# A change to a kernel

A Trainium2 kernel in raw Bass. Each change is traced through the code before it is run; then its result is given, and at the end why.

## The inputs

From the reference program:

~~~python
kernel_name = 'mk_conv_seq_d2_conv_nchw192_r2_618e9b'
~~~

The reference program's inputs, by name, type and shape:

~~~text
x: float32 [4, 96, 32, 32]
L0_conv_gamma: float32 [96]
L0_conv_beta: float32 [96]
L0_conv_W_in: float32 [96, 384]
L0_conv_conv_w: float32 [192, 4]
L0_conv_conv_b: float32 [192]
L0_conv_W_xproj: float32 [192, 38]
L0_conv_W_dt: float32 [6, 192]
L0_conv_b_dt: float32 [192]
L0_conv_A_log: float32 [192, 16]
L0_conv_D: float32 [192]
L0_conv_W_out: float32 [192, 96]
L1_conv_bn_gamma: float32 [96]
L1_conv_bn_beta: float32 [96]
L1_conv_qkv_w: float32 [288, 96]
L1_conv_qkv_b: float32 [288]
L1_conv_dm_w: float32 [49, 32, 7, 7]
L1_conv_dm_b: float32 [49]
L1_conv_rel_bias: float32 [49, 6]
L1_conv_proj_w: float32 [96, 96]
L1_conv_proj_b: float32 [96]
L1_conv_c1_w: float32 [384, 96]
L1_conv_c1_b: float32 [384]
L1_conv_c2_w: float32 [96, 384]
L1_conv_c2_b: float32 [96]
~~~

## The kernel

This version passes the check below. Parts that the changes do not touch are left out, as marked.

~~~python
from contextlib import ExitStack
import concourse.bass as bass
from concourse import mybir
import numpy as np
F32 = mybir.dt.float32
BF16 = mybir.dt.bfloat16
ALU = mybir.AluOpType
ACT = mybir.ActivationFunctionType
AX = mybir.AxisListType
B, C, H, W = 4, 96, 32, 32
L = H * W
HALF = L // 2
E_IN, N_ST, RANK, TAPS = 192, 16, 6, 4
PAD = TAPS - 1
E_LO, E_HI = 128, E_IN - 128
PAIR_ROWS = E_HI
# ... lines 17 to 23 stand in the diff
HP = H + 2 * R
IMAGES = B * HEADS
PAIRS = IMAGES // 2
TILES = IMAGES // 4
X4_ROWS = H + 3
DX_ORDER = (R, 0, 1, 2, 4, 5, 6)
# ... lines 30 to 39 left out
def cols(th, n=HALF):
    return slice(th * n, (th + 1) * n)
TILE_ORDER = [("L", 0, 0), ("L", 1, 0), ("H", 0, 0), ("L", 0, 1), ("L", 1, 1), ("H", 0, 1),
              ("L", 2, 0), ("H", 1, 0), ("L", 3, 0), ("L", 2, 1), ("H", 1, 1), ("L", 3, 1)]
N_TILES = len(TILE_ORDER)
UNITS = N_TILES * N_ST
XR_SLOT = (0, 1, 2, 3, 0, 4, 1, 2, 3, 4, 0, 1)
XR_TILES = 5
# ... lines 48 to 57 stand in the diff
    (49, "var", 2, 0), (50, "var", 2, 1), (51, "dt", 4, 0), (52, "dt", 4, 1), (53, "cen", 3, 0), (54, "cen", 3, 1),
    (56, "var", 3, 0), (57, "var", 3, 1), (58, "conv", 6, 0), (62, "conv", 6, 1), (66, "dt", 5, 0), (67, "dt", 5, 1),
    (68, "conv", 7, 0), (72, "conv", 7, 1), (76, "z", 1, 0), (77, "z", 1, 1),
    (79, "xp", 2, 0, 0), (81, "xp", 2, 0, 1), (84, "dt", 6, 0), (85, "dt", 6, 1),
    (86, "z", 2, 0), (87, "z", 2, 1), (88, "conv", 8, 0), (92, "conv", 8, 1), (97, "xp", 3, 0, 0), (99, "xp", 3, 0, 1),
    (101, "dt", 7, 0), (102, "dt", 7, 1), (103, "out", 0, 0), (104, "out", 0, 1), (106, "out", 1, 0),
    (107, "out", 1, 1), (109, "conv", 9, 0), (113, "dt", 8, 0),
    (114, "dt", 8, 1), (115, "conv", 9, 1), (119, "conv", 10, 0), (123, "conv", 10, 1), (128, "xp", 2, 1, 0),
    (130, "xp", 2, 1, 1), (133, "dt", 9, 0), (134, "dt", 9, 1), (135, "conv", 11, 0), (139, "conv", 11, 1),
    (144, "xp", 3, 1, 0), (146, "xp", 3, 1, 1), (149, "dt", 10, 0), (150, "dt", 10, 1), (151, "z", 3, 0),
    (152, "z", 3, 1), (162, "dt", 11, 0), (163, "dt", 11, 1), (166, "z", 4, 0), (167, "z", 4, 1),
# ... lines 69 to 75 stand in the diff
POOL_UNITS = (4, 18, 22, 36, 38, 46, 51, 53, 65, 68, 80, 83, 97, 99, 113, 117, 126, 130, 136, 147, 153, 163, 165, 177,
              181, 185, 189)
B_RING, B_AHEAD, B_LOAD = 2, 4, 4
MID_LAG, LOWEST_LAG = 5, 6
def groups_of(b):
# ... lines 81 to 89 left out
def tile_seqs(t):
    kind, i, d = TILE_ORDER[t]
# ... lines 92 to 94 left out
def mamba(nc, t, x1, early, bn_stats, bc_d):
    with ExitStack() as ctx:
        def sb(name, shape, dt=F32):
            return ctx.enter_context(nc.sbuf_tensor(name, shape, dt))
        def ps(name, shape):
            return ctx.enter_context(nc.psum_tensor(name, shape, F32))
        def sem(name):
            return ctx.enter_context(nc.semaphore(name))
        w_z = sb("w_z", [C, E_IN])
        w_taps = sb("w_taps", [C, TAPS, E_IN])
        w_x = sb("w_x", [128, 2, ROWS])
        w_dt = sb("w_dt", [ROWS, E_IN])
        w_out = sb("w_out", [128, 2, C])
        a_neg = sb("a_neg", [128, 2, N_ST])
        conv_b, b_dt, d_skip = (sb(n, [128, 2]) for n in ("conv_b", "b_dt", "d_skip"))
        norm = sb("norm", [C, 3])
        minus_one = sb("minus_one", [128, 1])
        center = sb("center", [C, 2, C])
# ... lines 113 to 124 stand in the diff
        z = sb("z", [128, L])
        y = sb("y", [128, 3, L])
        dbc = sb("dbc", [ROWS, 4, L])
        st = sb("st", [ROWS - RANK, 4, L], BF16)
        mid = sb("mid", [2 * N_ST, L], BF16)
        c_rep = sb("c_rep", [128, C_RING, L])
        a = sb("a", [128, A_RING, L])
# ... lines 132 to 137 stand in the diff
        loaded = [sem(f"loaded{i}") for i in range(4)]
        set_up = sem("set_up")
        a_exp = sem("a_exp")
        job_done = sem("job_done")
        left_act = sem("left_act")
        left_dve = sem("left_dve")
        squared = sem("squared")
# ... lines 145 to 150 stand in the diff
        st_rest = sem("st_rest")
        st_mid = sem("st_mid")
        st_done = sem("st_done")
        soft_act = sem("soft_act")
        soft = sem("soft")
# ... lines 156 to 159 left out
        spread = sem("spread")
# ... lines 161 to 163 left out
        hc_done = sem("hc_done")
# ... lines 165 to 172 left out
        block = ctx.enter_context(nc.Block())
        def J(*job):
            return JOBS.index(job) + 1
        def bank(*job):
            return f_ps[:, J(*job) % 2, :]
# ... lines 178 to 183 stand in the diff
            return 0 if TILE_ORDER[t][0] == "L" else 1
        @block.sync
        def _(sp):
            def both(column, name):
# ... lines 188 to 201 stand in the diff
                 (w_out[E_HI:128, 1, :], t["W_out"][E_LO:E_IN])] + both(d_skip, "D") +
                [(x1[:, b, :], t["x"][b]) for b in (2, 3)],
            ]
            assert [len(g) for g in groups] == LOADS
            for group, done in zip(groups, loaded):
                for dst, src in group:
                    sp.dma_start(dst, src).then_inc(done, 16)
            for dst, src in early.loads:
                sp.dma_start(dst, src).then_inc(early.loaded, 16)
            def replicate(ring, slot, k, first_row, done):
                kind, i, d = TILE_ORDER[k // N_ST]
# ... lines 213 to 243 left out
        def _(pe):
            def free(n):
                if n > 2:
                    left(pe, n - 2)
            def norm_job(name, b, th):
                n = J(name, b, th)
                free(n)
                if name == "cen":
                    pe.matmul(bank(name, b, th)[0:C, :], center[:, 0, :], x1[:, b, cols(th)], start=True,
# ... lines 253 to 259 stand in the diff
                s = (2 * PAD - j if d else j) + th * HALF
# ... lines 261 to 267 stand in the diff
                else:
                    for part in range(2):
                        mm = pe.matmul(out[E_HI * part:E_HI * part + E_HI, :], w_taps[:, j, E_LO:E_IN],
                                       xn[:, 2 * i + part, s:s + HALF], start=(j == 0), stop=(j == TAPS - 1))
                if j == TAPS - 1:
                    mm.then_inc(job_done, 1)
            def xp_job(b, d, th, part):
                out = bank("xp", b, d, th)[0:ROWS, :]
# ... lines 276 to 285 stand in the diff
            def dt_job(tile, th):
                n = J("dt", tile, th)
# ... lines 288 to 294 stand in the diff
                mm.then_inc(job_done, 1)
            def z_job(g, th):
                n = J("z", g, th)
                free(n)
                tile = group_tiles(g)[0]
                for b, _ in tile_seqs(tile):
                    w = w_z[:, 0:E_LO] if kind_of(tile) == 0 else w_z[:, E_LO:E_IN]
                    mm = pe.matmul(bank("z", g, th)[tile_rows(tile, b), :], w,
                                   xn[:, b, PAD + th * HALF:PAD + th * HALF + HALF], start=True, stop=True)
                mm.then_inc(job_done, 1)
            def out_job(b, th, part):
# ... lines 306 to 315 left out
                mm = pe.matmul(out[0:C, :], w_out[rows, kind_of(tile), :], y[rows, g % 3, cols(th)],
                               start=(part == 0), stop=(part == 1))
                if part == 1:
                    mm.then_inc(job_done, 1)
# ... lines 320 to 331 left out
                    if name == "out" and at == k:
                        out_job(*job, 0)
                    if name == "out" and at + 1 == k and groups_of(job[0])[1] != LAST_GROUP:
                        out_job(*job, 1)
            def spread_b(k):
# ... lines 337 to 347 stand in the diff
                        mm = pe.matmul(bu[rows, k % 2, cols(th)],
                                       pick[:, n:n + 1].to_broadcast([ROWS - RANK, rows.stop - rows.start]),
                                       st[:, seq_slot(b, d), cols(th)], start=True, stop=True)
                mm.then_inc(spread, 1)
            def sum_states(k):
                tile, n = divmod(k, N_ST)
# ... lines 354 to 369 left out
                if n in (SKIP_UNIT, SKIP_UNIT + 1):
                    if tile == 0:
                        pe.wait_ge(d_spread, 2)
                    half = cols(n - SKIP_UNIT)
                    pe.matmul(y_ps[:, half], d_diag[:, kind_of(tile), :], xr_of(tile)[:, half], start=False, stop=False)
                for th in range(2):
                    mm = pe.matmul(y_ps[:, cols(th)], ident[:, :], hc[:, k % HC_RING, cols(th)],
                                   start=(n == 0 and d == 0), stop=(n == N_ST - 1))
                    if k == UNITS - 1:
                        mm.then_inc(summed_last, 1)
# ... lines 380 to 395 stand in the diff
                    xp_job(0, 0, th, part)
            for th in range(2):
                dt_job(0, th)
# ... lines 399 to 405 stand in the diff
                spread_b(k + 1)
                front(k)
                if k >= SUM_LAG:
                    sum_states(k - SUM_LAG)
            for k in range(UNITS - SUM_LAG, UNITS):
# ... lines 411 to 413 left out
        @block.scalar
        def _(act):
            def leave(job, out, src, func=ACT.Identity, **kw):
                act.wait_ge(job_done, J(*job))
                nc.scalar.activation(out, src, func, **kw).then_inc(left_act, 1)
# ... lines 419 to 438 stand in the diff
                if th == 0 and tile in XR_BEFORE:
                    act.wait_ge(summed, N_ST * XR_BEFORE[tile] + SKIP_UNIT + 2)
                leave(("conv", tile, th), xr_of(tile)[:, cols(th)], bank("conv", tile, th),
                      bias=conv_b[:, kind_of(tile):kind_of(tile) + 1])
            def silu(tile):
                left(act, J("conv", tile, 1))
                nc.scalar.activation(xr_of(tile), xr_of(tile), ACT.Silu).then_inc(xr_ready, 1)
            def xp_left(b, d, th):
                slot = seq_slot(b, d)
                if b >= 2 and th == 0:
                    act.wait_ge(c_stored[slot], 16)
                    act.wait_ge(st_done, SEQS.index((b - 2, d)) + 1)
                    act.wait_ge(job_done, J("dt", tile_of("H", 0, d), 1))
                leave(("xp", b, d, th), dbc[:, slot, cols(th)], bank("xp", b, d, th)[0:ROWS, :], ACT.Copy)
# ... lines 453 to 458 stand in the diff
            def middle(b, d):
                slot, i = seq_slot(b, d), SEQS.index((b, d))
# ... lines 461 to 468 stand in the diff
                    if tile:
                        act.wait_ge(soft, 4 * tile)
                    if tile >= 2:
                        act.wait_ge(exp_done, N_ST * (tile - 1))
                act.wait_ge(job_done, J("dt", tile, th))
                nc.scalar.activation(dt[:, tile % 2, cols(th)], bank("dt", tile, th), ACT.Relu,
                                     bias=b_dt[:, kind:kind + 1])
                nc.scalar.activation(t3[:, cols(th)], bank("dt", tile, th), ACT.Abs, bias=b_dt[:, kind:kind + 1])\
                    .then_inc(left_act, 1)
            def softplus(tile):
                left(act, J("dt", tile, 1))
                nc.scalar.activation(t3[:, :], t3[:, :], ACT.Exp, scale=-1.0).then_inc(soft_act, 1)
                act.wait_ge(soft_act, 4 * tile + 1)
                nc.scalar.activation(t4[:, :], t3[:, :], ACT.Ln, bias=1.0).then_inc(soft_act, 1)
                if tile >= 2:
                    act.wait_ge(bu_done, products_before(N_ST * (tile - 1)))
                nc.scalar.activation(u[:, tile % 2, :], t3[:, :], ACT.Identity, bias=1.0).then_inc(soft_act, 1)
                act.wait_ge(soft_act, 4 * tile + 3)
                nc.scalar.activation(u[:, tile % 2, :], u[:, tile % 2, :], ACT.Identity, bias=minus_one[:, 0:1])\
                    .then_inc(soft_act, 1)
            def z_left(g, th):
# ... lines 490 to 492 left out
                if th == 1:
                    left(act, J("z", g, 1))
                    nc.scalar.activation(z[:, :], z[:, :], ACT.Silu).then_inc(z_ready, 1)
# ... lines 496 to 518 left out
            def decay(k):
                if k >= UNITS:
                    return
                tile, n = divmod(k, N_ST)
                if n == 0:
                    act.wait_ge(soft, 4 * tile + 3)
                if k >= A_RING:
                    act.wait_ge(scanned, k - A_RING + 1)
                nc.scalar.activation(a[:, k % A_RING, :], dt[:, tile % 2, :], ACT.Exp,
                                     scale=a_neg[:, kind_of(tile), n:n + 1]).then_inc(exp_done, 1)
            def copy_b(k):
# ... lines 530 to 534 left out
                nc.scalar.activation(bu[:, k % 2, :], b_rep[:, i % B_RING, :], ACT.Copy).then_inc(b_copied, 1)
            def copy_y(k):
                tile, n = divmod(k - SUM_LAG, N_ST)
                if n == 0 and 0 < tile <= N_TILES and TILE_ORDER[tile - 1][2] == 0:
                    g = 3 * ((tile - 1) // 6) + (tile - 1) % 3
                    act.wait_ge(summed, N_ST * tile)
                    if g >= 3:
                        for b, _ in tile_seqs(group_tiles(g - 3)[0]):
                            act.wait_ge(job_done, J("out", b, 1))
                    nc.scalar.activation(y[:, g % 3, :], y_ps[:, :], ACT.Copy).then_inc(y_copied, 1)
            act.wait_ge(loaded[0], 16 * LOADS[0])
            act.wait_ge(set_up, 1)
            nc.scalar.preload_act_table_set("natural_log_exp_and_others")
# ... lines 548 to 602 stand in the diff
            engine.tensor_tensor(t4[:, :], t4[:, :], u[:, tile % 2, :], ALU.subtract).then_inc(soft, 1)
        def soft_more(engine, eng, tile):
            eng.wait_ge(soft, 4 * tile + 1)
            engine.tensor_tensor(t4[:, :], t4[:, :], t3[:, :], ALU.add).then_inc(soft, 1)
        def soft_sum(engine, eng, tile):
            eng.wait_ge(soft, 4 * tile + 2)
# ... lines 609 to 615 stand in the diff
            def front(k):
                for at, name, *job in PLAN:
                    done = DONE_AT[(name, *job)]
                    if name == "xp" and job[2] == 1:
                        if done + 1 == k:
                            rest(nc.gpsimd, pool, SEQS.index(tuple(job[0:2])))
# ... lines 622 to 634 left out
            def read_out(k):
# ... lines 636 to 639 left out
                nc.gpsimd.tensor_tensor(hc[:, k % HC_RING, :], h[:, k % H_RING, :], c_rep[:, k % C_RING, :],
                                        ALU.mult).then_inc(hc_done, 1)
            def b_product(k):
                if k not in POOL_UNITS:
                    return
                i, tile = POOL_UNITS.index(k), k // N_ST
                pool.wait_ge(soft, 4 * (tile + 1))
# ... lines 647 to 652 stand in the diff
                    read_out(k)
                front(k)
        @block.vector
        def _(dve):
            def add_out(b, th):
                dve.wait_ge(job_done, J("out", b, th))
                nc.vector.scalar_tensor_tensor(out=x1[:, b, cols(th)], in0=bank("out", b, th)[0:C, :], scalar=0.5,
                                               in1=x1[:, b, cols(th)], op0=ALU.mult, op1=ALU.add)\
                    .then_inc(left_dve, 1)
            def gate(g):
                dve.wait_ge(summed, N_ST * (group_tiles(g)[1] + 1))
                dve.wait_ge(z_ready, g + 1)
                nc.vector.tensor_tensor(y[:, g % 3, :], y_ps[:, :], z[:, :], ALU.mult).then_inc(gated, 1)
            def times_b(k):
                tile, n = divmod(k, N_ST)
                if n == 0:
                    dve.wait_ge(soft, 4 * (tile + 1))
                dve.wait_ge(spread, products_before(k + 1))
                nc.vector.tensor_tensor(bu[:, k % 2, :], bu[:, k % 2, :], u[:, tile % 2, :], ALU.mult)\
                    .then_inc(bu_done, 1)
            def scan(k):
                d = TILE_ORDER[k // N_ST][2]
                dve.wait_ge(exp_done, k + 1)
                if k in POOL_UNITS:
                    dve.wait_ge(b_copied, POOL_UNITS.index(k) + 1)
# ... lines 678 to 681 left out
                nc.vector.tensor_tensor_scan(
                    scan_order(h[:, k % H_RING, :], d), scan_order(a[:, k % A_RING, :], d),
                    scan_order(bu[:, k % 2, :], d), 0.0, ALU.mult, ALU.add).then_inc(scanned, 1)
            def front(k):
# ... lines 686 to 688 left out
                tile, n = divmod(k - SUM_LAG + 1, N_ST)
                if n == 0 and 0 < tile <= N_TILES and TILE_ORDER[tile - 1][2] == 1:
                    gate(3 * ((tile - 1) // 6) + (tile - 1) % 3)
            for b in range(B):
                nc.vector.memset(xn[:, b, 0:PAD], 0.0)
# ... lines 694 to 721 stand in the diff
                scan(k)
                front(k)
            dve.wait_ge(scanned, UNITS)
            dve.wait_ge(c_in[(UNITS - 1) % C_RING], 16 * c_loads(UNITS - 1))
            dve.wait_ge(summed, UNITS - HC_RING)
            nc.vector.tensor_tensor(hc[:, (UNITS - 1) % HC_RING, :], h[:, (UNITS - 1) % H_RING, :],
                                    c_rep[:, (UNITS - 1) % C_RING, :], ALU.mult).then_inc(hc_last, 1)
# ... lines 729 to 744 left out
def attention(nc, t, x1, early, bn_stats, scratch):
    scores_d, v_d, o_d = scratch
    with ExitStack() as ctx:
        def sb(name, shape, dt=F32):
            return ctx.enter_context(nc.sbuf_tensor(name, shape, dt))
        def ps(name, shape):
            return ctx.enter_context(nc.psum_tensor(name, shape, F32))
        def sem(name):
            return ctx.enter_context(nc.semaphore(name))
# ... lines 754 to 785 left out
        loaded = sem("l1_loaded")
# ... lines 787 to 790 left out
        job_done = sem("g_done")
        left_act = sem("left_act")
# ... lines 793 to 800 left out
        soft = sem("soft")
# ... lines 802 to 819 left out
        def put_image(eng, image):
# ... lines 821 to 823 left out
            if p >= X4_RING // 2:
                eng.wait_ge(scored, 2 * (p - X4_RING // 2) + 2)
# ... lines 826 to 839 left out
        def left(eng, name):
            mine = [n for n in JOB if by_dve(n) == by_dve(name)]
            eng.wait_ge(left_dve if by_dve(name) else left_act, mine.index(name) + 1)
        @block.sync
        def _(sp):
# ... lines 845 to 851 left out
            def load_weights():
                with nc.allow_non_contiguous_dma(reason="small weights"):
                    for dst, src in second:
                        sp.dma_start(dst, src).then_inc(loaded, 16)
# ... lines 856 to 890 left out
            def load_o(b):
                sp.wait_ge(o_stored, 64 * ((HEADS * b + HEADS - 1) // 4 + 1))
                if b:
                    sp.wait_ge(job_done, JOB["mlp", b - 1, 1])
# ... lines 895 to 920 left out
            for b in range(B):
                for th in range(2):
                    left(sp, ("mlp", b, 8 + th))
                    sp.dma_start(t["out"][b][:, cols(th)], x1[:, b, cols(th)]).then_inc(out_s, 16)
# ... lines 925 to 927 left out
        def _(pe):
# ... lines 929 to 931 left out
            def bank(job):
                return g_ps[:, job % G_BANKS, :]
            def bias(m):
# ... lines 935 to 937 left out
                pe.matmul(bank(n)[0:w.stop - w.start, 0:1], qkv_w[:, w], bn_shift[:, :], start=True,
                          stop=True).then_inc(job_done, 1)
            def qkv(b, i):
# ... lines 941 to 944 left out
                pe.matmul(bank(n)[0:w.stop - w.start, :], qkv_s[:, w], x1[:, b, cols(th)], start=True,
                          stop=True).then_inc(job_done, 1)
            def score(p):
                pe.wait_ge(x4_in[p % 3], 16 * 8 * (p // 3 + 1))
                for th in range(2):
# ... lines 950 to 952 left out
                    for n, (w, rows, y0, dx) in enumerate(taps):
# ... lines 954 to 956 left out
                        for i in range(2):
                            out = sc_ps[64 * i:64 * i + 64, th, :].rearrange("p (y x) -> p y x", x=W)
                            mm = pe.matmul(out[:, 0:height, lo:hi], w[:, dx, :],
                                           x4[0:rows, (2 * p + i) % X4_RING, y:y + height, dx + lo - R:dx + hi - R],
                                           start=(n == 0), stop=(n == len(taps) - 1))
                    mm.then_inc(scored, 1)
            def mlp(b, i):
                n = JOB["mlp", b, i]
                free(n)
                if i < 2:
                    if i == 0:
                        pe.wait_ge(o_in, 16 * (b + 1))
                    pe.matmul(bank(n)[0:C, :], proj_w[:, :], o[:, cols(i)], start=True, stop=True)\
                        .then_inc(job_done, 1)
                elif i < 8:
                    m, th = (i - 2) % 3, (i - 2) // 3
                    left(pe, ("mlp", b, th))
                    pe.matmul(bank(n)[:, :], c1_w[:, 128 * m:128 * m + 128], x1[:, b, cols(th)], start=True,
                              stop=True).then_inc(job_done, 1)
                else:
                    th = i - 8
                    left(pe, ("mlp", b, 4 + 3 * th))
                    for m in range(3):
                        mm = pe.matmul(bank(n)[0:C, :], c2_w[:, m, :], up[:, m, cols(th)], start=(m == 0),
                                       stop=(m == 2))
                    mm.then_inc(job_done, 1)
            pe.wait_ge(early.loaded, 16 * len(early.loads))
# ... lines 984 to 988 left out
            pe.wait_ge(loaded, 16 * L1_LOADS)
# ... lines 990 to 998 left out
        def _(act):
            def qkv(b, i):
                n = JOB["qkv", b, i]
                m, th = i // 2, i % 2
                act.wait_ge(job_done, n)
# ... lines 1004 to 1015 left out
                nc.scalar.activation(dst, src, ACT.Identity, bias=qkv_bias[0:rows, m:m + 1],
                                     scale=qkv_scale[0:rows, m:m + 1]).then_inc(left_act, 1)
            def store_scores(p):
                if p == 0:
                    act.wait_ge(rel_ready, 1)
                for th in range(2):
# ... lines 1022 to 1024 left out
                    nc.scalar.activation(sc[:, p % 2, cols(th)], sc_ps[:, th, :], ACT.Identity,
                                         bias=rel[:, p % 3:p % 3 + 1]).then_inc(sc_out, 1)
# ... lines 1027 to 1040 left out
            def mlp(b):
                for i in range(2, 8):
# ... lines 1043 to 1045 left out
                    nc.scalar.activation(up[:, m, cols(th)], g_ps[:, n % G_BANKS, :], ACT.Gelu,
                                         bias=c1_b[:, m:m + 1]).then_inc(left_act, 1)
# ... lines 1048 to 1102 left out
        def _(dve):
# ... lines 1104 to 1118 left out
            def bias(m):
# ... lines 1120 to 1132 left out
            def mlp_out(b, i):
                n = JOB["mlp", b, i]
                bias = proj_b if i < 2 else c2_b
# ... lines 1136 to 1204 left out
class Early:
    def __init__(self, nc, t, ctx):
        def sb(name, shape):
            return ctx.enter_context(nc.sbuf_tensor(name, shape, F32))
        self.qkv_w, self.qkv_b, self.qkv_scale = sb("qkv_w", [C, 3 * C]), sb("qkv_b", [128, 3]), sb("qkv_scale", [128, 3])
        self.bn = sb("bn", [C, 2])
        self.loaded = ctx.enter_context(nc.semaphore("early_loaded"))
# ... lines 1212 to 1215 left out
def program(nc, t):
# ... lines 1217 to 1219 left out
    with ExitStack() as ctx:
        x1 = ctx.enter_context(nc.sbuf_tensor("x1", [C, B, L], F32))
# ... lines 1222 to 1225 left out
def constants():
    center = np.stack([np.eye(C) - 1.0 / C, np.full((C, C), 1.0 / C)], 1)
    q_scale = np.ones((128, 3))
    q_scale[:, 0:2] = np.tile(np.repeat([HD ** -0.5, 1.0], HD), 4)[:, None]
    return {"center": center, "ident": np.eye(128), "pick": np.tile(np.eye(2 * N_ST, N_ST), (3, 1)),
# ... lines 1231 to 1263 left out
~~~

## The check

Each version is built for the chip and then run in the instruction-level simulator with its race detector on. The run must end, and the outputs must be finite and agree with the reference within bounds. A version can fail by a data race, a semaphore race, a deadlock, NaN or inf, wrong values, a read of memory that it has not written, or a refusal by the build. The simulator fills memory that was never written with NaN and refuses most reads of bytes that still belong to an earlier tile. The race detector takes semaphore waits and drains, with what follows from them, as order. Queue order serves between TensorE's matmuls and transposes, except in the row-tile case below; on another engine it does not order a compute instruction's write after an earlier compute instruction's read, whatever the distance. It also counts as data races, when nothing orders them, two engines on one PSUM bank and 32-partition quadrant, reads included; two matmuls from different row tiles of one tiling mode into one bank and quadrant; and two Pool instructions in which different Q7 cores both read or both write the same 16 partitions, the cores being counted from each operand's start partition. A wait on an engine's compute instruction covers its earlier compute instructions. Most reads of SBUF or PSUM bytes last written under another tensor's name are refused, padding included.

## Change 1, to the kernel above

~~~diff
--- before.py
+++ after.py
@@ -17,7 +17,7 @@
 LN_EPS = 1e-5
 A_RING, H_RING, HC_RING, C_RING, SUM_LAG = 4, 4, 4, 4, 3
 ROWS = 3 * 2 * N_ST + RANK
-LOADS = [4, 7, 12, 8]
+LOADS = [2, 9, 12, 8]
 HEADS, HD, WIN = 6, 16, 7
 K2 = WIN * WIN
 R = WIN // 2
@@ -48,10 +48,12 @@
 XR_BEFORE = {4: 0, 6: 1, 7: 2, 8: 3, 9: 5, 10: 4, 11: 6}
 SKIP_UNIT = 2
 STEPS = {"conv": TAPS, "xp": 2, "out": 2}
-FIRST = [("cen", 0), ("var", 0), ("cen", 1), ("var", 1), ("conv", 0), ("conv", 2), ("xp", 0, 0), ("dt", 0),
-         ("conv", 1)]
+START = [("cen", 0, 0), ("cen", 0, 1), ("var", 0, 0), ("var", 0, 1), ("cen", 1, 0), ("cen", 1, 1), ("conv", 0, 0),
+         ("var", 1, 0), ("var", 1, 1), ("conv", 0, 1), ("conv", 2, 0), ("conv", 2, 1), ("xp", 0, 0, 0), ("xp", 0, 0, 1),
+         ("dt", 0, 0), ("dt", 0, 1), ("conv", 1, 0), ("conv", 1, 1)]
+EARLY = 4
 PLAN = [
-    (0, "xp", 1, 0, 0), (2, "xp", 1, 0, 1), (5, "dt", 1, 0), (6, "dt", 1, 1), (7, "conv", 3, 0), (11, "conv", 3, 1),
+    (1, "xp", 1, 0, 0), (3, "xp", 1, 0, 1), (6, "dt", 1, 0), (7, "dt", 1, 1), (7, "conv", 3, 0), (11, "conv", 3, 1),
     (15, "conv", 5, 0), (19, "dt", 2, 0), (20, "dt", 2, 1), (20, "conv", 5, 1), (25, "xp", 0, 1, 0),
     (27, "xp", 0, 1, 1), (29, "conv", 4, 0), (33, "dt", 3, 0), (34, "dt", 3, 1), (35, "conv", 4, 1),
     (40, "xp", 1, 1, 0), (42, "xp", 1, 1, 1), (44, "z", 0, 0), (45, "z", 0, 1), (46, "cen", 2, 0), (47, "cen", 2, 1),
@@ -69,7 +71,7 @@
     (182, "z", 5, 0), (183, "z", 5, 1), (184, "out", 2, 0),
     (185, "out", 2, 1), (187, "out", 3, 0), (188, "out", 3, 1)]
 LAST_GROUP = 5
-JOBS = [f + (th,) for f in FIRST for th in range(2)] + [p[1:] for p in PLAN]
+JOBS = START + [p[1:] for p in PLAN]
 DONE_AT = {p[1:]: p[0] + STEPS.get(p[1], 1) for p in PLAN}
 CONVS = [j[1] for j in JOBS if j[0] == "conv" and j[2] == 0]
 SEQS = [j[1:3] for j in JOBS if j[0] == "xp" and j[3] == 0]
@@ -113,12 +115,12 @@
         ident = sb("ident", [128, 128])
         d_diag = sb("d_diag", [128, 2, 128])
         pick = sb("pick", [ROWS - RANK, N_ST], BF16)
+        pick_f = sb("pick_f", [ROWS - RANK, N_ST])
         xn = sb("xn", [C, B, PAD + L + PAD])
         var = sb("var", [C, L])
         t3, t4 = sb("t3", [128, L]), sb("t4", [128, L])
         conv_w_rows = t3[0:C, 0:TAPS * E_IN].rearrange("p (j e) -> p j e", j=TAPS)
         w_in = t3[0:C, TAPS * E_IN:(TAPS + 1) * E_IN]
-        pick_f = t4[0:ROWS - RANK, 0:N_ST]
         xr = sb("xr", [128, XR_TILES, L])
         dt = sb("dt", [128, 2, L])
         u = sb("u", [128, 2, L])
@@ -132,6 +134,8 @@
         h = sb("h", [128, H_RING, L])
         hc = sb("hc", [128, HC_RING, L])
         b_rep = sb("b_rep", [128, B_RING, L])
+        var_1 = hc[0:C, 0, :]
+        st_left = hc[0:ROWS - RANK, 1, :]
         bu = ps("bu", [128, 2, L])
         y_ps = ps("y_ps", [128, L])
         f_ps = ps("f_ps", [128, 2, HALF])
@@ -145,6 +149,12 @@
         inverse = sem("inverse")
         scaled = sem("scaled")
         normalised = sem("normalised")
+        taps_ready = sem("taps_ready")
+        inverse_half = sem("inverse_half")
+        scaled_half = sem("scaled_half")
+        normal_half = sem("normal_half")
+        abs_half = sem("abs_half")
+        soft_half = sem("soft_half")
         xr_ready = sem("xr_ready")
         c_stored = [sem(f"c_stored{i}") for i in range(4)]
         st_high = sem("st_high")
@@ -178,6 +188,11 @@
         def left(eng, n):
             same = [j for j in JOBS[:n] if (j[0] == "out") == (JOBS[n - 1][0] == "out")]
             eng.wait_ge(left_dve if JOBS[n - 1][0] == "out" else left_act, len(same))
+        def x_ready(eng, t):
+            if t == 2:
+                left(eng, J("conv", 2, 1))
+            else:
+                eng.wait_ge(xr_ready, max(CONVS.index(t), 1))
         def xr_of(t):
             return xr[:, XR_SLOT[t], :]
         def kind_of(t):
@@ -188,14 +203,13 @@
                 return [(column[:, 0:1], t[name][0:E_LO]), (column[0:E_HI, 1:2], t[name][E_LO:E_IN]),
                         (column[E_HI:128, 1:2], t[name][E_LO:E_IN])]
             groups = [
-                [(x1[:, 0, :], t["x"][0]), (center[:, :, :], t["center"]), (norm[:, 0:1], t["gamma"]),
-                 (norm[:, 1:2], t["beta"])],
-                [(x1[:, 1, :], t["x"][1]),
+                [(x1[:, 0, :], t["x"][0]), (center[:, :, :], t["center"])],
+                [(x1[:, 1, :], t["x"][1]), (norm[:, 0:1], t["gamma"]), (norm[:, 1:2], t["beta"]),
                  (conv_w_rows.rearrange("p j e -> p (j e)"), t["conv_w"].to_broadcast([C, TAPS * E_IN])),
                  (w_in, t["W_in"][:, 0:E_IN]), (w_z[:, :], t["W_in"][:, E_IN:])] + both(conv_b, "conv_b"),
                 [(w_x[:, 0, :], t["W_xproj"][0:E_LO]), (w_x[0:E_HI, 1, :], t["W_xproj"][E_LO:E_IN]),
                  (w_x[E_HI:128, 1, :], t["W_xproj"][E_LO:E_IN]), (w_dt[ROWS - RANK:ROWS, :], t["W_dt"]),
-                 (pick_f, t["pick"]), (ident[:, :], t["ident"]), (a_neg[:, 0, :], t["A_log"][0:E_LO]),
+                 (pick_f[:, :], t["pick"]), (ident[:, :], t["ident"]), (a_neg[:, 0, :], t["A_log"][0:E_LO]),
                  (a_neg[0:E_HI, 1, :], t["A_log"][E_LO:E_IN]), (a_neg[E_HI:128, 1, :], t["A_log"][E_LO:E_IN])] +
                 both(b_dt, "b_dt"),
                 [(w_out[:, 0, :], t["W_out"][0:E_LO]), (w_out[0:E_HI, 1, :], t["W_out"][E_LO:E_IN]),
@@ -253,7 +267,8 @@
                               stop=True).then_inc(job_done, 1)
                 else:
                     pe.wait_ge(squared, 2 * b + th + 1)
-                    pe.matmul(bank(name, b, th)[0:C, :], center[:, 1, :], var[:, cols(th)], start=True,
+                    squares = var_1 if b == 1 else var
+                    pe.matmul(bank(name, b, th)[0:C, :], center[:, 1, :], squares[:, cols(th)], start=True,
                               stop=True).then_inc(job_done, 1)
             def conv_job(tile, th, j):
                 kind, i, d = TILE_ORDER[tile]
@@ -261,7 +276,13 @@
                 out = bank("conv", tile, th)
                 if j == 0:
                     free(J("conv", tile, th))
-                    pe.wait_ge(normalised, (i if kind == "L" else 2 * i + 1) + 1)
+                    b = i if kind == "L" else 2 * i + 1
+                    if b >= 2:
+                        pe.wait_ge(normalised, b - 1)
+                    elif tile < 3:
+                        pe.wait_ge(normal_half, 2 * b + th + 1)
+                    else:
+                        pe.wait_ge(normal_half, 2 * b + 2)
                 if kind == "L":
                     mm = pe.matmul(out, w_taps[:, j, 0:E_LO], xn[:, i, s:s + HALF], start=(j == 0),
                                    stop=(j == TAPS - 1))
@@ -276,10 +297,13 @@
                 low, high = tile_of("L", b, d), tile_of("H", b // 2, d)
                 if part == 0:
                     free(J("xp", b, d, th))
-                    pe.wait_ge(xr_ready, CONVS.index(low) + 1)
+                    x_ready(pe, low)
                     pe.matmul(out, w_x[:, 0, :], xr_of(low)[:, cols(th)], start=True, stop=False)
                 else:
-                    pe.wait_ge(xr_ready, CONVS.index(high) + 1)
+                    if high == 2 and b == 0:
+                        left(pe, J("conv", 2, th))
+                    else:
+                        x_ready(pe, high)
                     rows = tile_rows(high, b)
                     pe.matmul(out, w_x[rows, 1, :], xr_of(high)[rows, cols(th)], start=False,
                               stop=True).then_inc(job_done, 1)
@@ -288,7 +312,7 @@
                 free(n)
                 rank = slice(ROWS - RANK, ROWS)
                 for b, d in tile_seqs(tile):
-                    left(pe, J("xp", b, d, 1))
+                    left(pe, J("xp", b, d, th if tile == 0 else 1))
                     w = w_dt[rank, 0:E_LO] if kind_of(tile) == 0 else w_dt[rank, E_LO:E_IN]
                     mm = pe.matmul(bank("dt", tile, th)[tile_rows(tile, b), :], w,
                                    dbc[rank, seq_slot(b, d), cols(th)], start=True, stop=True)
@@ -337,11 +361,17 @@
                 if k >= UNITS or k in POOL_UNITS:
                     return
                 tile, n = divmod(k, N_ST)
-                if n == 0:
+                if n == 0 and tile or k == EARLY:
                     for s in tile_seqs(tile):
                         pe.wait_ge(st_done, SEQS.index(s) + 1)
                 if k >= 2:
                     pe.wait_ge(scanned, k - 1)
+                if k < EARLY:
+                    for th in range(2):
+                        mm = pe.matmul(bu[:, k % 2, cols(th)], pick_f[0:2 * N_ST, n:n + 1].to_broadcast([2 * N_ST, 128]),
+                                       dbc[0:2 * N_ST, 0, cols(th)], start=True, stop=True)
+                    mm.then_inc(spread, 1)
+                    return
                 for th in range(2):
                     for b, d in tile_seqs(tile):
                         rows = tile_rows(tile, b)
@@ -380,16 +410,21 @@
                 if k < UNITS - 1:
                     mm.then_inc(summed, 1)
             pe.wait_ge(loaded[0], 16 * LOADS[0])
-            for name, b in FIRST[0:4]:
-                if name == "cen" and b == 1:
-                    pe.wait_ge(loaded[1], 16 * LOADS[1])
-                for th in range(2):
-                    norm_job(name, b, th)
-            pe.wait_ge(set_up, 3)
-            for tile in (0, 2):
-                for th in range(2):
-                    for j in range(TAPS):
-                        conv_job(tile, th, j)
+            for th in range(2):
+                norm_job("cen", 0, th)
+            for th in range(2):
+                norm_job("var", 0, th)
+            pe.wait_ge(loaded[1], 16 * LOADS[1])
+            for th in range(2):
+                norm_job("cen", 1, th)
+            pe.wait_ge(taps_ready, 2)
+            for j in range(TAPS):
+                conv_job(0, 0, j)
+            for th in range(2):
+                norm_job("var", 1, th)
+            for tile, th in ((0, 1), (2, 0), (2, 1)):
+                for j in range(TAPS):
+                    conv_job(tile, th, j)
             pe.wait_ge(loaded[2], 16 * LOADS[2])
             for th in range(2):
                 for part in range(2):
@@ -399,7 +434,7 @@
             for th in range(2):
                 for j in range(TAPS):
                     conv_job(1, th, j)
-            pe.wait_ge(set_up, 4)
+            pe.wait_ge(set_up, 2)
             spread_b(0)
             pe.wait_ge(loaded[3], 16 * LOADS[3])
             for k in range(UNITS):
@@ -419,20 +454,41 @@
             def xi(b, s):
                 return xn[:, b, PAD + s.start:PAD + s.stop]
             def center_left(b, th):
-                if b >= 1:
-                    act.wait_ge(inverse, b)
+                if b == 3:
+                    act.wait_ge(inverse, 1)
                 leave(("cen", b, th), xi(b, cols(th)), bank("cen", b, th)[0:C, :])
+                if b < 2:
+                    return
                 left(act, J("cen", b, th))
-                if b >= 1:
-                    act.wait_ge(scaled, b)
+                if b == 3:
+                    act.wait_ge(scaled, 1)
                 nc.scalar.activation(var[:, cols(th)], xi(b, cols(th)), ACT.Square).then_inc(squared, 1)
             def variance_left(b, th):
                 leave(("var", b, th), var[:, cols(th)], bank("var", b, th)[0:C, :], ACT.Ln, bias=norm[:, 2:3])
                 if th == 1:
                     left(act, J("var", b, 1))
                     nc.scalar.activation(var[:, :], var[:, :], ACT.Exp, scale=-0.5).then_inc(inverse, 1)
+            def variance_half(b, th):
+                half = (var_1 if b == 1 else var)[:, cols(th)]
+                leave(("var", b, th), half, bank("var", b, th)[0:C, :], ACT.Ln, bias=norm[:, 2:3])
+                left(act, J("var", b, th))
+                nc.scalar.activation(half, half, ACT.Exp, scale=-0.5).then_inc(inverse_half, 1)
+            def affine_half(b, th):
+                act.wait_ge(scaled_half, 2 * b + th + 1)
+                nc.scalar.activation(xi(b, cols(th)), xi(b, cols(th)), ACT.Identity, scale=norm[:, 0:1],
+                                     bias=norm[:, 1:2]).then_inc(normal_half, 1)
+            def soft_half_logs(th):
+                half = cols(th)
+                act.wait_ge(job_done, J("dt", 0, th))
+                nc.scalar.activation(t3[:, half], bank("dt", 0, th), ACT.Abs, bias=b_dt[:, 0:1]).then_inc(abs_half, 1)
+                act.wait_ge(abs_half, th + 1)
+                nc.scalar.activation(t3[:, half], t3[:, half], ACT.Exp, scale=-1.0).then_inc(soft_act, 1)
+                nc.scalar.activation(dt[:, 0, half], bank("dt", 0, th), ACT.Relu, bias=b_dt[:, 0:1])\
+                    .then_inc(left_act, 1)
+                act.wait_ge(soft_act, 2 * th + 1)
+                nc.scalar.activation(t4[:, half], t3[:, half], ACT.Ln, bias=1.0).then_inc(soft_act, 1)
             def affine(b):
-                act.wait_ge(scaled, b + 1)
+                act.wait_ge(scaled, b - 1)
                 nc.scalar.activation(xi(b, cols(0, L)), xi(b, cols(0, L)), ACT.Identity, scale=norm[:, 0:1],
                                      bias=norm[:, 1:2]).then_inc(normalised, 1)
             def conv_left(tile, th):
@@ -453,6 +509,8 @@
                 if th == 1:
                     left(act, J("xp", b, d, 1))
                     act.dma_start(bc_d[2 * b + d], dbc[0:2 * N_ST, slot, :]).then_inc(c_stored[slot], 16)
+                    if (b, d) == (0, 0):
+                        return
                     if b >= 2:
                         act.wait_ge(spread, products_before(N_ST * (tile_of("H", 0, d) + 1)))
                     nc.scalar.activation(st[:, slot, :], dbc[0:ROWS - RANK, slot, :], ACT.Copy).then_inc(st_high, 1)
@@ -461,8 +519,9 @@
                 act.wait_ge(st_rest, i + 1)
                 if i:
                     act.wait_ge(st_done, i)
-                nc.scalar.activation(st[64:96, slot, :], dbc[64:96, slot, :], ACT.Copy).then_inc(st_mid, 1)
-                nc.scalar.activation(mid[0:32, :], dbc[0:32, slot, :], ACT.Copy).then_inc(st_mid, 1)
+                rest = st_left if i == 0 else dbc[:, slot, :]
+                nc.scalar.activation(st[64:96, slot, :], rest[64:96, :], ACT.Copy).then_inc(st_mid, 1)
+                nc.scalar.activation(mid[0:32, :], rest[0:32, :], ACT.Copy).then_inc(st_mid, 1)
             def dt_left(tile, th):
                 kind = kind_of(tile)
                 if th == 0:
@@ -548,55 +607,62 @@
             for th in range(2):
                 center_left(0, th)
             for th in range(2):
-                variance_left(0, th)
+                variance_half(0, th)
+            act.wait_ge(loaded[1], 16 * LOADS[1])
             for th in range(2):
                 center_left(1, th)
-            affine(0)
-            for th in range(2):
-                variance_left(1, th)
-            affine(1)
+                affine_half(0, th)
             act.wait_ge(loaded[2], 16 * LOADS[2])
             nc.scalar.activation(a_neg[:, :, :], a_neg[:, :, :], ACT.Exp).then_inc(a_exp, 1)
+            conv_left(0, 0)
+            for th in range(2):
+                variance_half(1, th)
+            for th in range(2):
+                affine_half(1, th)
+            conv_left(0, 1)
+            silu(0)
+            for th in range(2):
+                leave(("conv", 2, th), xr_of(2)[:, cols(th)], bank("conv", 2, th), ACT.Silu, bias=conv_b[:, 1:2])
+            nc.scalar.preload_act_table_set("natural_log_exp_and_others")
+            for th in range(2):
+                xp_left(0, 0, th)
+            for th in range(2):
+                soft_half_logs(th)
+            nc.scalar.activation(st[:, 0, :], dbc[0:ROWS - RANK, 0, :], ACT.Copy).then_inc(st_high, 1)
             act.wait_ge(set_up, 3)
-            for tile in (0, 2):
-                for th in range(2):
-                    conv_left(tile, th)
-                silu(tile)
-            nc.scalar.preload_act_table_set("natural_log_exp_and_others")
-            act.wait_ge(set_up, 4)
-            for th in range(2):
-                xp_left(0, 0, th)
-            for th in range(2):
-                dt_left(0, th)
-            softplus(0)
+            for k in range(2):
+                decay(k)
             middle(0, 0)
             for th in range(2):
                 conv_left(1, th)
+            for k in range(2, A_RING - 1):
+                decay(k)
             silu(1)
             nc.scalar.preload_act_table_set("natural_log_exp_and_others")
-            act.wait_ge(set_up, 5)
-            for k in range(A_RING - 1):
-                decay(k)
             for k in range(UNITS):
                 copy_y(k)
                 copy_b(k + 1)
                 decay(k + A_RING - 1)
                 front(k)
         def scale_norm(engine, eng, b):
-            eng.wait_ge(inverse, b + 1)
+            eng.wait_ge(inverse, b - 1)
             engine.tensor_tensor(xn[:, b, PAD:PAD + L], xn[:, b, PAD:PAD + L], var[:, :], ALU.mult)\
                 .then_inc(scaled, 1)
         def rest(engine, eng, i):
             b, d = SEQS[i]
             slot = seq_slot(b, d)
             eng.wait_ge(st_high, i + 1)
+            if i == 0:
+                engine.tensor_tensor(st_left, dbc[0:96, slot, :], st[:, slot, :], ALU.subtract).then_inc(st_rest, 1)
+                return
             eng.wait_ge(c_stored[slot], 16 * (b // 2 + 1))
             engine.tensor_tensor(dbc[0:96, slot, :], dbc[0:96, slot, :], st[:, slot, :], ALU.subtract)\
                 .then_inc(st_rest, 1)
         def lowest(engine, eng, i):
             slot = seq_slot(*SEQS[i])
             eng.wait_ge(st_mid, 2 * i + 2)
-            engine.tensor_tensor(st[0:32, slot, :], dbc[0:32, slot, :], mid[0:32, :], ALU.subtract)\
+            rest = st_left[0:32, :] if i == 0 else dbc[0:32, slot, :]
+            engine.tensor_tensor(st[0:32, slot, :], rest, mid[0:32, :], ALU.subtract)\
                 .then_inc(st_done, 1)
         def soft_lost(engine, eng, tile):
             eng.wait_ge(soft_act, 4 * tile + 4)
@@ -609,7 +675,7 @@
             engine.tensor_tensor(dt[:, tile % 2, :], dt[:, tile % 2, :], t4[:, :], ALU.add).then_inc(soft, 1)
         def dt_times_x(engine, eng, tile):
             eng.wait_ge(soft, 4 * tile + 3)
-            eng.wait_ge(xr_ready, CONVS.index(tile) + 1)
+            x_ready(eng, tile)
             engine.tensor_tensor(u[:, tile % 2, :], dt[:, tile % 2, :], xr_of(tile), ALU.mult).then_inc(soft, 1)
         @block.gpsimd
         def _(pool):
@@ -647,6 +713,14 @@
                 pool.wait_ge(b_in[i % B_RING], 16 * b_loads(i))
                 nc.gpsimd.tensor_tensor(b_rep[:, i % B_RING, :], b_rep[:, i % B_RING, :], u[:, tile % 2, :],
                                         ALU.mult).then_inc(b_times_u, 1)
+            pool.wait_ge(loaded[1], 16 * LOADS[1])
+            for part in range(2):
+                j = slice(2 * part, 2 * part + 2)
+                nc.gpsimd.tensor_tensor(w_taps[:, j, :], conv_w_rows[:, j, :],
+                                        w_in.unsqueeze(1).broadcast_to([C, 2, E_IN]), ALU.mult)\
+                    .then_inc(taps_ready, 1)
+            rest(nc.gpsimd, pool, 0)
+            lowest(nc.gpsimd, pool, 0)
             for k in range(UNITS):
                 b_product(k + B_AHEAD)
                 if k < UNITS - 1:
@@ -694,28 +768,47 @@
                 nc.vector.memset(xn[:, b, PAD + L:], 0.0)
             nc.vector.memset(minus_one[:, :], -1.0)
             nc.vector.memset(norm[:, 2:3], LN_EPS).then_inc(set_up, 1)
-            dve.wait_ge(loaded[1], 16 * LOADS[1])
-            for part in range(2):
-                j = slice(2 * part, 2 * part + 2)
-                nc.vector.tensor_tensor(w_taps[:, j, :], conv_w_rows[:, j, :],
-                                        w_in.unsqueeze(1).broadcast_to([C, 2, E_IN]), ALU.mult)\
-                    .then_inc(set_up, 1)
+            def square(b, th):
+                xc = xn[:, b, PAD + th * HALF:PAD + th * HALF + HALF]
+                left(dve, J("cen", b, th))
+                nc.vector.tensor_tensor((var_1 if b == 1 else var)[:, cols(th)], xc, xc, ALU.mult).then_inc(squared, 1)
+            def scale_half(b, th):
+                xc = xn[:, b, PAD + th * HALF:PAD + th * HALF + HALF]
+                dve.wait_ge(inverse_half, 2 * b + th + 1)
+                nc.vector.tensor_tensor(xc, xc, (var_1 if b == 1 else var)[:, cols(th)], ALU.mult)\
+                    .then_inc(scaled_half, 1)
+            def soft_first(th):
+                half = cols(th)
+                dve.wait_ge(soft_act, 2 * th + 1)
+                nc.vector.tensor_scalar(u[:, 0, half], t3[:, half], 1.0, None, ALU.add).then_inc(soft_half, 1)
+                dve.wait_ge(soft_half, 3 * th + 1)
+                nc.vector.scalar_tensor_tensor(out=u[:, 0, half], in0=u[:, 0, half], scalar=-1.0, in1=t3[:, half],
+                                               op0=ALU.add, op1=ALU.subtract).then_inc(soft_half, 1)
+                left(dve, J("dt", 0, th))
+                dve.wait_ge(soft_half, 3 * th + 2)
+                nc.vector.tensor_tensor(dt[:, 0, half], dt[:, 0, half], u[:, 0, half], ALU.subtract)\
+                    .then_inc(soft_half, 1)
+                dve.wait_ge(soft_act, 2 * th + 2)
+                dve.wait_ge(soft_half, 3 * th + 3)
+                nc.vector.tensor_tensor(dt[:, 0, half], dt[:, 0, half], t4[:, half], ALU.add).then_inc(soft, 1)
+                dve.wait_ge(soft, 2 * th + 1)
+                x_ready(dve, 0)
+                nc.vector.tensor_tensor(u[:, 0, half], dt[:, 0, half], xr_of(0)[:, half], ALU.mult).then_inc(soft, 1)
             for b in range(2):
-                scale_norm(nc.vector, dve, b)
+                for th in range(2):
+                    square(b, th)
+                for th in range(2):
+                    scale_half(b, th)
             dve.wait_ge(loaded[2], 16 * LOADS[2])
-            nc.vector.tensor_copy(pick[:, :], pick_f).then_inc(set_up, 1)
+            nc.vector.tensor_copy(pick[:, :], pick_f[:, :]).then_inc(set_up, 1)
             dve.wait_ge(a_exp, 1)
             nc.vector.tensor_scalar(a_neg[:, :, :], a_neg[:, :, :], -1.0, None, ALU.mult).then_inc(set_up, 1)
             dve.wait_ge(loaded[3], 16 * LOADS[3])
             for kind in range(2):
                 nc.vector.tensor_scalar(d_diag[:, kind, :], ident[:, :], d_skip[:, kind:kind + 1], None, ALU.mult)\
                     .then_inc(d_spread, 1)
-            rest(nc.vector, dve, 0)
-            soft_lost(nc.vector, dve, 0)
-            soft_more(nc.vector, dve, 0)
-            soft_sum(nc.vector, dve, 0)
-            dt_times_x(nc.vector, dve, 0)
-            lowest(nc.vector, dve, 0)
+            for th in range(2):
+                soft_first(th)
             for k in range(UNITS):
                 if k not in POOL_UNITS:
                     times_b(k)
~~~

### Trace

1. Hunks in order.
- LOADS becomes [2, 9, 12, 8].
- START replaces FIRST, EARLY = 4, and the first PLAN entries move.
- JOBS is built from START.
- `pick_f` becomes its own tensor instead of a piece of t4.
- `var_1 = hc[0:C, 0, :]` and `st_left = hc[0:ROWS - RANK, 1, :]` alias the hc ring.
- Six semaphores are added.
- `x_ready` is added.
- DMA groups 0 and 1 are re-split.
- PE: variance reads var_1 for b=1; conv waits on normal_half; xp and dt waits go by half; spread_b for k<4 reads dbc directly; the prologue is reordered.
- ACT: half-wise variance, affine and softplus; direct Silu for tile 2; `middle` reads st_left for i=0; decay(0..2) moves.
- Shared helpers: `rest` and `lowest` use st_left for i=0.
- Pool: w_taps products, then rest(0) and lowest(0), before its loop.
- DVE: square, scale_half, soft_first.

2. DMA counts. Group 0 has x1 and center, 2. Group 1 has x1, gamma, beta, conv_w, w_in, w_z and three from both, 9. Group 2 has 3+1+1+1+3+3 = 12. They match LOADS. Gamma and beta are read by affine_half, after ACT's wait on loaded[1].

3. Does left_act still count in job order? ACT empties cen 0 twice, var 0 twice, cen 1 twice, conv(0,0), var 1 twice, conv(0,1), conv 2 twice, xp twice, dt twice, conv 1 twice. This is START. The PE issues the same order. Bank n%2 is freed by `left(pe, n - 2)`. For dt, the increment sits on the Relu, after the Abs that reads the same bank on ACT.

4. Normalisation. square(0,0) writes var and increments squared to 1; the PE waits for 1; ACT takes Ln and then Exp after `left`; inverse_half is 1; scale_half writes xn in place. Can its write meet square's earlier DVE read of xn? The chain squared, job_done, left_act, inverse_half orders them. The affine waits on scaled_half. b=1 uses var_1, so var is not reused until b=2, whose ACT Square follows scaled_half. squared has reached 4 by then, so 2b+th+1 = 5 is right for b=2. inverse and scaled restart at b-1 = 1.

5. Conv readiness. For d=0, th=0, j=3, columns 3..514 are read, all from half 0 or the pad. conv(0,0) waits for normal_half 1; conv(2,th) for 3 and 4; conv(1,th) the same. The pads were set before set_up 1, which ACT waited for before normal_half. w_taps is covered by taps_ready 2. t3 is overwritten by ACT only after dt jobs, which come after the PE's taps_ready wait.

6. xr_ready. CONVS begins 0, 2, 1, 3. Tile 2 increments nothing. x_ready(0) waits for 1 and x_ready(1) for index 2; silu(1) is the second increment. Later indices match the count less the missing one. Tile 2 uses left(conv,2,1), and its part of xp(0,0,th) uses left(conv,2,th), which covers the half it reads.

7. soft_first. Half 0: soft_act 1 and 2, soft_half 1 to 3, soft 1 and 2. Half 1: soft_act 3 and 4, soft_half 4 to 6, soft 3 and 4. Each dependent DVE step has a wait. The last write of u follows soft_half 3th+3, which covers the subtract's read of u. decay(0) waits for soft 3, so both halves of dt are summed. These agree with the 4-per-tile counts used afterwards.

8. spread_b for k=0..3. It reads pick_f (loaded[2]) and dbc[0:32, 0]; dt_job(0,1) on the PE had waited for xp th=1. K=32 operands both start at partition 0. The product picks B row n, which the three bf16 pieces otherwise sum to. Is st ready when it is first used? The condition `n == 0 and tile or k == EARLY` comes after `if k >= UNITS or k in POOL_UNITS: return`. 4 is in POOL_UNITS, so the st_done wait for tile 0 is never issued. spread_b(5), in PE iteration 4, reads st slot 0. Iteration 3 ran sum_states(0), which consumes hc of unit 0. Its wait lines are left out, but it must follow hc_done 1, from Pool's read_out(0), behind lowest(0). A wait on an engine's compute instruction covers its earlier compute instructions, so this skipped wait is replaced by accident.

9. The hc aliases. var_1 is slot 0. Its last access is DVE scale_half(1,1). read_out(0) multiplies h of unit 0, so it follows scanned 1, which is later on DVE. That access is ordered.

10. st_left is slot 1. Pool rest(0) writes it. ACT reads rows 64:96 and 0:32 in middle(0,0) after st_rest 1 and raises st_mid to 2. Pool lowest(0) waits for st_mid 2, then reads `rest = st_left[0:32, :]` and increments st_done to 1. The ACT reads and the first Pool write are thus known to Pool.

11. The next writer of slot 1 is Pool's read_out(1): `hc[:, k % HC_RING, :]` with k=1, all 128 partitions. Does anything order lowest(0)'s read before that write? Both are on Pool, where the check gives no order to a write after an earlier read at any distance. The Trainium skill's GPSIMD page likewise says completion does not hold back the next Pool instruction. A path is needed from st_done 1, or from a later Pool completion, to a wait before read_out(1).

12. Follow the candidates. read_out(1) needs scanned 2. scan(1) needs exp_done 2, from decay(1), which ACT issues before `middle(0, 0)`. It also needs spread for units 0 and 1, and the early branch has no st_done wait. scanned 1 and 2 and soft 4 come from DVE, whose prologue no longer calls rest or lowest. b_product(4) waits for soft 4 and b_in, the latter from loads after c_stored, which ACT issues before the split. ACT's own st_done wait begins at i=1; the PE's hc_done wait first comes in iteration 3. None reaches back from lowest(0). Before the change st_left did not exist, and `lowest` for i=0 ran on DVE before the scans.

13. Lines 636 to 639 of read_out, 678 to 681 of scan and the sync loop are left out. The printed tail for the last unit waits on scanned, c_in and summed, none of which carries st_done. An unseen extra wait or explicit drain would be the only closure.

14. Deadlock check: Pool waits for st_high and st_mid; ACT waits for soft 3 and set_up 3 from DVE; DVE waits for loads and ACT's earlier work. No cycle. xp(1,0) at PE unit 1 waits for silu(1), issued in ACT's prologue. pick_f adds 64 bytes per partition.

15. Weighing. Values, counts and readiness hold where printed. The skipped EARLY wait is covered by the hc_done chain. The remaining fault is Pool's lowest(0) reading hc slot 1, rows 0:32, against Pool's read_out(1) writing it, with no completion wait between them on the visible paths. The forecast is a data race, with some doubt left by the unseen wait lines.

Verdict before the run: it fails with a data race (chance of passing: 24 in 100).

### Result

The version failed with a data race.

~~~text
RaceCondition: Single-core race (core 0)
WRITE(hc) without proper synchronization with prior op READ(hc) which is Pool instruction #9, but this WRITE is only synchronized with Pool instructions through #8.
Prior Instruction I-3337 :  PL TensorTensor wait:S[st_mid]>=2 out=[dt.bfloat16@st_set:[[4096, 32], [1, 1024]]] in=[dt.float32@hc_set+1024:[[4096, 32], [1, 1024]], dt.bfloat16@mid_set:[[1024, 32], [1, 1024]]] op=AluOpType.subtract  update:S[st_done]++1
Current Instruction I-3346 :  PL TensorTensor wait:S[c_in1]>=16 out=[dt.float32@hc_set+1024:[[4096, 128], [1, 1024]]] in=[dt.float32@h_set+1024:[[4096, 128], [1, 1024]], dt.float32@c_rep_set+1024:[[4096, 128], [1, 1024]]] op=AluOpType.mult  update:S[hc_done]++1
~~~

## Trying a fix

Steps 10 to 12 found it: I-3337 is `lowest(nc.gpsimd, pool, 0)` reading `st_left`, slot 1 of `hc`, as Pool instruction #9; I-3346 is `read_out(1)` overwriting that slot, synchronized only through #8. Pool must wait for `st_done` 1 before its loop.

~~~diff
--- before.py
+++ after.py
@@ -722,4 +722,5 @@
             rest(nc.gpsimd, pool, 0)
             lowest(nc.gpsimd, pool, 0)
+            pool.wait_ge(st_done, 1)
             for k in range(UNITS):
                 b_product(k + B_AHEAD)
~~~

The wait covers instruction #9, so every later Pool write of `hc` follows the read. No cycle appears: `lowest` for i=0 needs only `st_mid` 2, from `middle(0, 0)`, which precedes any need of Pool's loop. The second increment of `st_done` follows the first through ACT's wait in `middle`, so the count is safe. The skipped wait at `EARLY` stays covered through `hc_done`. A second fault among left-out lines is the main risk. Chance of passing: 84 in 100.

The patched version passed the check.

The pass confirms that a wait for `st_done` 1 on Pool closes this race, and the check found no second fault behind it. It cures the fault under the check; the patched version was not run on a chip. `b_product(4)` and `read_out(0)` now wait too, though `read_out(1)` is the first later write of slot 1. That the skipped `EARLY` wait is covered through `hc_done` rests on left-out lines of `sum_states`, which the forecast states as fact.

## Why change 1 failed

The deciding rule comes from the check: outside TensorE, queue order does not order a compute instruction's write after an earlier compute instruction's read. Before the change `st_left` did not exist, so no scratch read touched hc slot 1, and `lowest` for i=0 ran on DVE ahead of the scans.

On a chip this pair is likely harmless (not run). Both operands start at partition 0, so cores 0 and 1 read partitions 0–31 and later write those same partitions. The Trainium skill's GPSIMD page has each core finish its share before starting the next instruction, and places the hazard between different cores.

The trace in hindsight. The forecast before the first run was right. Step 11 decided it by pairing `lowest(0)`'s read with `read_out(1)`'s write, and step 12 ruled out the visible paths. Step 11 cites the GPSIMD page on Pool order but leaves out that the page's hazard is between different cores, whereas here the same cores serve partitions 0–31. Steps 8 and 12 rested on the left-out `hc_done` wait of `sum_states`. Step 13 left open the hidden lines of `read_out`, `scan` and the sync loop; the result settles that none of them carries `st_done` to this write. Its remark that none of the last unit's waits carries `st_done` is false as written: `scanned` at `UNITS` follows the PE's `st_done` wait for tile 11 through `spread`. That count comes long after `read_out(1)`, so the forecast is not affected. The `EARLY` wait skipped because 4 is in `POOL_UNITS` is unchanged in the patched version, and its pass fits step 8's closure.

To carry over. When a scratch tile is aliased onto a ring slot and its last reader, a compute instruction, moves to the engine that next writes that slot with a compute instruction, look for an order from the completion of that reader, or of a later compute instruction on its engine, to the write, by one wait, a chain of waits or an explicit drain; under this check, queue order on an engine other than TensorE does not supply it.
